# A change to a kernel

A Trainium2 kernel in raw Bass. Each change is traced through the code before it is run; then its result is given, and at the end why.

## The inputs

From the reference program:

~~~python
kernel_name = 'mk_seq_preln_d1_jaxref_r8_fcc31f'
_drawn_inputs = setup_inputs
def setup_inputs(seed: int=0):
    np.random.seed(seed)
    _w = jnp.asarray
    def _L0_attn_setup():
        import jax, jax.numpy as jnp
        import numpy as np
        B, T, C = (64, 32, 128)
        N_HEAD, HEAD_SIZE, KV_RANK = (16, 64, 128)
        BLOCK_SIZE = 32
        key = jax.random.key(seed)
        ks = jax.random.split(key, 5)
        HD = N_HEAD * HEAD_SIZE
        def init(k, shape):
            fan_in = shape[0]
            bound = 1.0 / np.sqrt(fan_in)
            return jax.random.uniform(k, shape, jnp.float32, -bound, bound)
        return {'x': jax.random.normal(ks[0], (B, T, C), jnp.float32), 'w_kv_down': init(ks[1], (C, KV_RANK)), 'w_kv_up': init(ks[2], (KV_RANK, 2 * HD)), 'w_q': init(ks[3], (C, HD)), 'w_out': init(ks[4], (HD, C))}
    _L0_attn_in = _L0_attn_setup()
    def _L0_ffn_setup():
        import jax, jax.numpy as jnp
        import numpy as np
        D_MODEL = 128
        HIDDEN = 512
        NUM_EXPERTS = 8
        TOP_K = 2
        DEPTH = 12
        DEPTH_SCALE = 1.0 / np.sqrt(DEPTH)
        key = jax.random.key(seed)
        k_x, k_r, k_g, k_u, k_d = jax.random.split(key, 5)
        s_in = 1.0 / np.sqrt(D_MODEL)
        s_hid = 1.0 / np.sqrt(HIDDEN)
        return {'x': jax.random.normal(k_x, (2, 256, D_MODEL), dtype=jnp.float32), 'Wr': jax.random.normal(k_r, (D_MODEL, NUM_EXPERTS), dtype=jnp.float32) * s_in, 'Wg': jax.random.normal(k_g, (NUM_EXPERTS, D_MODEL, HIDDEN), dtype=jnp.float32) * s_in, 'Wu': jax.random.normal(k_u, (NUM_EXPERTS, D_MODEL, HIDDEN), dtype=jnp.float32) * s_in, 'Wd': jax.random.normal(k_d, (NUM_EXPERTS, HIDDEN, D_MODEL), dtype=jnp.float32) * s_hid}
    _L0_ffn_in = _L0_ffn_setup()
    _d = {'L0_attn_x': _L0_attn_in['x'], 'L0_attn_w_kv_down': _L0_attn_in['w_kv_down'], 'L0_attn_w_kv_up': _L0_attn_in['w_kv_up'], 'L0_attn_w_q': _L0_attn_in['w_q'], 'L0_attn_w_out': _L0_attn_in['w_out'], 'L0_ffn_Wr': _L0_ffn_in['Wr'], 'L0_ffn_Wg': _L0_ffn_in['Wg'], 'L0_ffn_Wu': _L0_ffn_in['Wu'], 'L0_ffn_Wd': _L0_ffn_in['Wd']}
    _x0 = _d['L0_attn_x']
    _d['L0_attn_x'] = jax.random.normal(jax.random.fold_in(jax.random.key(seed), 1), (8, 512, 128), dtype=_x0.dtype)
    del _x0
    return _d
def setup_inputs(seed=0):
    import zlib
    import numpy as np
    out = dict(_drawn_inputs(seed))
    spreads = {}
    factors = {'L0_attn_w_q': 6.597}
    for name, (base, spread) in spreads.items():
        noise = np.random.default_rng([zlib.crc32(name.encode()), seed]).standard_normal(out[name].shape)
        drawn = base * np.exp(spread * noise) if base else spread * noise
        out[name] = jnp.asarray(drawn.astype(out[name].dtype))
    for name, factor in factors.items():
        out[name] = (out[name] * factor).astype(out[name].dtype)
    return out
~~~

## The kernel

This version passes the check below. Parts that the changes do not touch are left out, as marked.

~~~python
from contextlib import ExitStack
import numpy as np
import concourse.bass as bass
from concourse import mybir
F32 = mybir.dt.float32
F32R = mybir.dt.float32r
BF16 = mybir.dt.bfloat16
I32 = mybir.dt.int32
U32 = mybir.dt.uint32
ALU = mybir.AluOpType
ACT = mybir.ActivationFunctionType
AX = mybir.AxisListType
P = 128
B, T, C = 8, 512, 128
NT = T // P
NH, HD = 16, 64
NP = NH // 2
R = 128
NTOK = B * T
TILES = NTOK // P
RING = 4
E, HID, K = 8, 512, 2
HC = HID // P
STEPS = B * NP
REGION = NTOK
XB = 4
FILLS = NP
ORDER = [1, 0, 2, 3]
POS = {i: k for k, i in enumerate(ORDER)}
ROW = C + 2
SLOTS = (NTOK * K + E * (P - 1)) // P
TURNS, LEFT = divmod(SLOTS, RING)
SCALE = HD ** -0.5
DEPTH_SCALE = 12 ** -0.5
EPS = 1e-5
MASKED = -1e30
BIG = 3e38
RANK_COL, TOTAL_COL = 64, 128
FAR = 2 * NTOK
def seen(eng, sem, count):
    if not isinstance(count, int) or count > 0:
        eng.wait_ge(sem, count)
def before(m, q):
    return (m, q - 1) if q else (m - 1, RING - 1)
def after(m, q):
    return (m, q + 1) if q < RING - 1 else (m + 1, 0)
def layer(nc, x, w_down, w_up, w_q, w_out, Wr, Wg, Wu, Wd, out):
    ctx = ExitStack()
    with ctx:
        def sb(name, shape, dt=F32):
            return ctx.enter_context(nc.sbuf_tensor(name, shape, dt))
        def sem(name):
            return ctx.enter_context(nc.semaphore(name))
        rows_dram = nc.dram_tensor("routed_rows", [E * REGION + P, ROW], F32).ap()
        X = sb("X", [P, TILES, C])
        XT = sb("XT", [P, 2, NTOK], F32R)
# ... lines 57 to 60 left out
        prob = sb("prob", [P, 2 * 1280])
        PT = sb("PT", [P, 2, NT, NT, P])
# ... lines 63 to 86 left out
        ones_bf = sb("ones_bf", [P, P], BF16)
        const_i = sb("const_i", [P, P], I32)
        expert_id = sb("expert_id", [P, NT, E])
        slot_id = sb("slot_id", [P, SLOTS])
# ... lines 91 to 99 left out
        weight = sb("weight", [P, K, NT])
        base = sb("base", [P, E])
        pos = sb("pos", [P, NT, E])
        picked = sb("picked", [P, K, NT, E])
        row_f = sb("row_f", [P, K, NT])
        row_i = sb("row_i", [P, K, NT], I32)
        count = sb("count", [1, E])
        count_i = sb("count_i", [1, E], I32)
        tiles_of = sb("tiles_of", [1, E])
        ends = sb("ends", [1, E])
        jump = sb("jump", [1, E])
        past, jumps = (prob[0:1, o:o + SLOTS * (E - 1)].rearrange("p (j e) -> p j e", e=E - 1) for o in (0, T))
        table_f = sb("table_f", [1, 3, SLOTS])
        table = sb("table", [1, 3, SLOTS], I32)
        landed = sb("landed", [1, RING * (TURNS + 2)])
        pad_row = sb("pad_row", [P, 1])
        gate_v = sb("gate_v", [P, 1], I32)
        gate_p = sb("gate_p", [P, RING + 1])
        meta_w = sb("meta_w", [P, RING])
        meta_row = sb("meta_row", [P, RING], I32)
        up_hi = Wb[:, :, :]
        up_lo = XT[:, :, :].rearrange("p a n -> p (a n)").rearrange("p (e n) -> p e n", e=E)
        x_in_tile = [routed[:, 0, q, :] for q in range(RING)]
        xT_tile = [xT_sb[:, q, :, :] for q in range(2)]
        silu_sb = [prob[:, q * T:(q + 1) * T] for q in range(2)]
        h_sb = [prob[:, (2 + q) * T:(3 + q) * T] for q in range(2)]
        hT_sb = [outT, xn2T]
        eo_sb = [prob[:, 4 * T + q * C:4 * T + (q + 1) * C] for q in range(2)]
        w_up_sb = W_ffn[:, 0:2, :].rearrange("p a n -> p (a n)")
        w_q_sb = W_ffn[:, 2, :]
        w_down_sb = W_ffn[:, 4, 0:R]
        Wq, Wk, Wv = ([Wb[:, a, :] for a in blocks] for blocks in ((2, 3), (6, 7), (0, 4)))
        low_ps = ctx.enter_context(nc.psum_tensor("low_ps", [P, 2 * T], F32))
        mid_ps = ctx.enter_context(nc.psum_tensor("mid_ps", [P, 2 * T], F32))
        top_ps = ctx.enter_context(nc.psum_tensor("top_ps", [P, 2 * T], F32))
        out_ps = ctx.enter_context(nc.psum_tensor("out_ps", [P, T], F32))
        post_ps = ctx.enter_context(nc.psum_tensor("post_ps", [P, T], F32))
        y_ps = low_ps[:, T:2 * T]
        g_ps = [top_ps[:, 0:T], top_ps[:, T:2 * T]]
        u_ps = [mid_ps[:, 0:T], mid_ps[:, T:2 * T]]
        eo_ps = [low_ps[:, 0:P], low_ps[:, T:T + P]]
        SCATTER_EARLY, SCATTER_LATE = {7: 0, 8: 2, 1: 4}, {7: 1, 8: 3, 1: 5, 2: 6, 3: 7}
        SPLIT_HI = [1, 5, 0, 4, 2, 6, 3, 7]
        SPLIT_AT = {2: 1, 3: 2, 5: 3, 6: 4, 7: 5, 8: 8}
        def scores_at(i, h):
            ps, o = [(mid_ps, 384), (low_ps, 0), (mid_ps, 0), (top_ps, 0)][i]
            return ps[:, h * T + o:h * T + o + P * (i + 1)]
        def p_pair(i):
            o = P * i * (i + 1)
            return prob[:, o:o + 2 * P * (i + 1)].rearrange("p (h k) -> p h k", h=2)
        def p_at(i, h):
            o = 128 * i * (i + 1) + h * 128 * (i + 1)
            return prob[:, o:o + 128 * (i + 1)]
        def pt_ps(i):
            w = P * (i + 1)
            if i == 1:
                return low_ps[:, 0:2 * w].rearrange("p (h j q) -> p h j q", h=2, q=P)
            ps, o = {0: (top_ps, 384), 2: (top_ps, 0), 3: (low_ps, 0)}[i]
            return ps[:, :].rearrange("p (h n) -> p h n", h=2)[:, :, o:o + w].rearrange("p h (j q) -> p h j q", q=P)
        def pt_sb(i):
            return PT[:, :, 0:i + 1, i, :]
        def chunk_of(n):
            return n // NP, (n % NP) // NT, n % NT
        x_in = [sem(f"x_in{k}") for k in range(B)]
        w_in = sem("w_in")
        wo_in = sem("wo_in")
        consts = sem("consts")
        S = {n: sem(n) for n in (
            "stats_a", "aggr_a", "rstd_a", "xn_done", "xT_ready", "xThi_done", "xTlo_done",
            "wdT_ready", "wdT_copied", "kv_ready", "whi_done", "wlo_done",
            "qk_ready", "qk_copied", "v_ready", "v_copied", "s_ready", "max_done", "exp_done", "inv_done", "norm_done",
            "t0_ready", "t1_ready", "t2_ready", "t3_ready", "t0_copied", "t1_copied", "t2_copied", "t3_copied",
            "y_ready", "y_copied", "out_ready",
            "outT_copied", "outT_ready", "x2_done", "stats2", "rstd2", "xn2_done", "xn2T_ready", "xn2T_copied", "rows_copied",
            "logits_ready", "routing", "chosen_done", "gap_done", "gap_exp_done", "ranks_ready", "rows_done", "rows_written", "dest_done", "base_set", "gated",
            "wr_in", "zero_tile", "ffn_up_in", "ffn_down_in", "table_done", "tabling", "split_hi", "split_lo",
            "x_tile_in0", "x_tile_in1", "x_tile_in2", "x_tile_in3", "x_tile_T", "x_hi", "x_lo", "meta_done", "g_ready", "u_ready", "silu_done", "h_done",
            "hT_ready", "hT_copied", "eo_ready", "eo_done", "eo_out0", "eo_out1", "eo_out2", "eo_out3", "x_out")}
        block = ctx.enter_context(nc.Block())
        @block.sync
        def _(sp):
            def load_x(b):
                sp.dma_start(X[:, b * NT:(b + 1) * NT, :],
                             x[b * T:(b + 1) * T, :].rearrange("(t p) c -> p t c", p=P)).then_inc(x_in[b], 16)
# ... lines 184 to 205 left out
            def load_tile(m, q):
                j = RING * m + q
                row = nc.sync.value_load(table[0:1, 1, bass.ds(j, 1)], min_val=0, max_val=E * REGION)
                src = rows_dram[bass.ds(nc.sync.snap(row), P), :]
                seen(sp, S["meta_done"], 2 * (j - RING + 1))
                sp.dma_start(x_in_tile[q], src).then_inc(S[f"x_tile_in{q}"], 16)
            for q in range(RING):
                load_tile(0, q)
# ... lines 214 to 218 left out
            for q in range(RING):
                sp.wait_ge(S[f"eo_out{q}"], 16 * (TURNS + (q < LEFT)))
        @block.gpsimd
        def _(pool):
# ... lines 223 to 226 left out
            nc.gpsimd.memset(W_dn[:, :, :, :].rearrange("p e h c -> p (e h c)")[:, 0:8 * ROW], 0.0).then_inc(S["zero_tile"], 1)
            pool.wait_ge(consts, 2)
            nc.gpsimd.affine_select(out=ident[:, :], in_=ident[:, :], compare_op=ALU.not_equal, fill=1.0,
                                    base=0, pattern=[[-1, P]], channel_multiplier=1).then_inc(consts, 1)
            nc.gpsimd.affine_select(out=mask[:, T - P:T], in_=mask[:, T - P:T], compare_op=ALU.is_ge, fill=MASKED,
                                    base=0, pattern=[[-1, P]], channel_multiplier=1).then_inc(consts, 1)
            nc.gpsimd.memset(before_bf[:, :], 0.0).then_inc(consts, 1)
            nc.gpsimd.memset(ones_bf[:, :], 1.0).then_inc(consts, 1)
            pool.wait_ge(consts, 7)
            nc.gpsimd.affine_select(out=before_bf[:, :], in_=before_bf[:, :], compare_op=ALU.is_ge, fill=1.0,
                                    base=0, pattern=[[-1, P]], channel_multiplier=1).then_inc(consts, 1)
            nc.gpsimd.iota(const_i[:, 0:NT * E], pattern=[[0, NT], [1, E]], base=0, channel_multiplier=0).then_inc(consts, 1)
            pool.wait_ge(consts, 9)
            nc.gpsimd.tensor_copy(expert_id[:, :, :].rearrange("p t e -> p (t e)"), const_i[:, 0:NT * E]).then_inc(consts, 1)
            pool.wait_ge(consts, 10)
            nc.gpsimd.iota(const_i[:, 0:SLOTS], pattern=[[1, SLOTS]], base=0, channel_multiplier=0).then_inc(consts, 1)
            pool.wait_ge(consts, 11)
            nc.gpsimd.tensor_copy(slot_id[:, :], const_i[:, 0:SLOTS]).then_inc(consts, 1)
            pool.wait_ge(consts, 12)
            nc.gpsimd.iota(const_i[:, 0:K * NT], pattern=[[0, K], [P, NT]], base=-FAR - T, channel_multiplier=1).then_inc(consts, 1)
            pool.wait_ge(consts, 13)
            nc.gpsimd.tensor_copy(dest[:, :, :].rearrange("p k t -> p (k t)"), const_i[:, 0:K * NT]).then_inc(consts, 1)
            pool.wait_ge(consts, 14)
            nc.gpsimd.iota(const_i[:, 0:E], pattern=[[0, E]], base=NTOK, channel_multiplier=1).then_inc(consts, 1)
            pool.wait_ge(consts, 15)
            nc.gpsimd.tensor_copy(pad_row[:, :], const_i[:, 0:1]).then_inc(consts, 1)
            pool.wait_ge(consts, 16)
            nc.gpsimd.iota(const_i[:, 0:RING * (TURNS + 2)], pattern=[[16, TURNS + 2], [0, RING]], base=-16, channel_multiplier=0).then_inc(consts, 1)
            pool.wait_ge(consts, 17)
            nc.gpsimd.tensor_copy(landed[:, :], const_i[0:1, 0:RING * (TURNS + 2)]).then_inc(consts, 1)
            pool.wait_ge(consts, 5)
            def pre_rstd(b):
                seen(pool, S["aggr_a"], NT * b + NT)
                nc.gpsimd.tensor_tensor(rstd_a[:, :], mv_a[:, :, 1], eps[:, :], ALU.add).then_inc(S["rstd_a"], 1)
                seen(pool, S["rstd_a"], 2 * b + 1)
                nc.gpsimd.tensor_tensor(rstd_a[:, :], rstd_a[:, :], power[:, :], ALU.pow).then_inc(S["rstd_a"], 1)
            def norm(n, i):
                seen(pool, S["inv_done"], NT * n + POS[i] + 1)
                nc.gpsimd.tensor_tensor(p_pair(i), p_pair(i),
                                        row_inv[:, i, :].unsqueeze(2).to_broadcast([P, 2, P * (i + 1)]),
                                        ALU.mult).then_inc(S["norm_done"], 1)
            def post_rstd(b):
                seen(pool, S["stats2"], 8 * b + 8)
                nc.gpsimd.tensor_tensor(rstd[:, 0:NT], mv[:, 0:NT, 1], eps[:, :], ALU.add).then_inc(S["rstd2"], 1)
                seen(pool, S["rstd2"], 2 * b + 1)
                nc.gpsimd.tensor_tensor(rstd[:, 0:NT], rstd[:, 0:NT], power[:, 0:NT], ALU.pow).then_inc(S["rstd2"], 1)
            def post_scatter(b, first, end):
                if first == 0:
                    seen(pool, S["rows_done"], b + 1)
                    nc.gpsimd.tensor_tensor(gate_p[:, RING:RING + 1], eps[:, 0:1], eps[:, 0:1], ALU.add)
                for k, t in [(k, t) for k in range(K) for t in range(NT)][first:end]:
                    nc.gpsimd.indirect_dma_start(
                        out=rows_dram, out_offset=bass.IndirectOffsetOnAxis(ap=row_i[:, k, t:t + 1], axis=0),
                        in_=routed[:, k, t, :], in_offset=None).then_inc(S["rows_written"], 16)
            def scatter_at(post, k, part):
                b = post if k > 6 else post - 1
                if b >= 0:
                    post_scatter(b, part, part + 1)
            def fill_last():
                nc.gpsimd.dma_start(rows_dram[E * REGION:E * REGION + P, :],
                                    W_dn[:, :, :, :].rearrange("p e h c -> p (e h c)")[:, 0:ROW]).then_inc(S["rows_written"], 16)
            def fill(k):
                n = E * REGION // P // 8 // FILLS
                nc.gpsimd.dma_start(
                    rows_dram[0:E * REGION, :].rearrange("(k p a r) c -> k p a (r c)", k=FILLS, p=P, a=n)[k, :, :, :],
                    W_dn[:, :, :, :].rearrange("p e h c -> p (e h c)")[:, 0:8 * ROW].unsqueeze(1).to_broadcast([P, n, 8 * ROW])
                    ).then_inc(S["rows_written"], 16)
            def step(n, k, pre=None, post=None, fills=False):
                if n:
                    norm(n - 1, 3)
                if pre is not None and k == 2:
                    pre_rstd(pre)
                if post is not None and k == 3:
                    post_rstd(post)
                if post is not None and k in SCATTER_EARLY:
                    scatter_at(post, k, SCATTER_EARLY[k])
                norm(n, 1)
                if fills and k < FILLS:
                    fill(k)
                norm(n, 0)
                if post is not None and k in SCATTER_LATE:
                    scatter_at(post, k, SCATTER_LATE[k])
                norm(n, 2)
            pre_rstd(0)
            pool.wait_ge(S["zero_tile"], 1)
            for k in range(NP + 1):
                step(k, k, pre=1, fills=True)
            fill_last()
            pool.wait_ge(S["rows_written"], 16 * (FILLS + 1))
            for m in range(1, B - 1):
                for k in range(1, NP + 1):
                    step(NP * m + k, k, pre=m + 1, post=m - 1)
            for k in range(1, NP):
                step(NP * (B - 1) + k, k, post=B - 2)
            norm(STEPS - 1, 3)
            post_scatter(B - 2, 2, 8)
            post_rstd(B - 1)
            post_scatter(B - 1, 0, 8)
            def scatter_tile(m, q):
                j = RING * m + q
                last = S[f"eo_out{(q - 1) % RING}"]
                if not isinstance(m, int):
                    pool.wait_ge(last, nc.gpsimd.value_load(table[0:1, 2, bass.ds(j, 1)], min_val=16, max_val=16 * TURNS))
                else:
                    seen(pool, last, 16 * (m + 1 if q else m))
                seen(pool, S["eo_done"], j + 1)
                nc.gpsimd.tensor_tensor(gate_p[:, q:q + 1], eps[:, 0:1], eps[:, 0:1], ALU.add)\
                    .then_inc(S["gated"], 1)
                nc.gpsimd.indirect_dma_start(
                    out=out, out_offset=bass.IndirectOffsetOnAxis(ap=meta_row[:, q:q + 1], axis=0),
                    in_=eo_sb[q % 2], in_offset=None, bounds_check=NTOK + P - 1, oob_is_err=True,
                    compute_op=ALU.add).then_inc(S[f"eo_out{q}"], 16)
            pool.wait_ge(S["table_done"], 1)
            pool.wait_ge(S["x_out"], 16 * B)
            for q in range(RING):
                scatter_tile(0, q)
            with pool.Fori(1, TURNS) as m:
                for q in range(RING):
                    scatter_tile(m, q)
            for q in range(LEFT):
                scatter_tile(TURNS, q)
        @block.scalar
        def _(act):
            act.wait_ge(S["wdT_ready"], 1)
            nc.scalar.activation(wdT[:, :], post_ps[:, 0:P], ACT.Copy).then_inc(S["wdT_copied"], 1)
            nc.scalar.activation(Wq[0], w_q_sb, ACT.Copy).then_inc(S["whi_done"], 1)
            def pre_hi(b):
                seen(act, S["xT_ready"], b + 1)
                nc.scalar.activation(XT[:, 0, b * T:(b + 1) * T], post_ps[:, :], ACT.Copy).then_inc(S["xThi_done"], 1)
            act.wait_ge(S["kv_ready"], 1)
            nc.scalar.activation(Wk[0], top_ps[:, :], ACT.Copy).then_inc(S["whi_done"], 1)
            pre_hi(0)
            act.wait_ge(S["kv_ready"], 2)
            nc.scalar.activation(Wv[0], mid_ps[:, :], ACT.Copy).then_inc(S["whi_done"], 1)
            def qk_copy(n):
                seen(act, S["qk_ready"], n + 1)
                nc.scalar.activation(qk_sb[:, :, :].rearrange("p a n -> p (a n)"), mid_ps[:, :], ACT.Copy).then_inc(S["qk_copied"], 1)
            def exps(n, i):
                for h in range(2):
                    seen(act, S["max_done"], 8 * n + 2 * POS[i] + h + 1)
                    nc.scalar.activation(p_at(i, h), p_at(i, h), ACT.Exp, bias=neg_max[:, i, h:h + 1], scale=-1.0,
                                         accum_out=row_sum[:, i, h:h + 1]).then_inc(S["exp_done"], 1)
            def t3_copy(n):
                seen(act, S["t3_ready"], n + 1)
                nc.scalar.activation(pt_sb(3), pt_ps(3), ACT.Copy).then_inc(S["t3_copied"], 1)
            def v_copy(n, half, t, bank=0):
                seen(act, S["v_ready"], n + 1)
                nc.scalar.activation(v_sb[:, half, t, :], mid_ps[:, bank * T:(bank + 1) * T], ACT.Copy).then_inc(S["v_copied"], 1)
            def step(n, k, cur=True, prev=True, nxt=True, pre=None, post=None, v=True):
                if post is not None and k == 1:
                    post_out(post)
# ... lines 378 to 396 left out
            def split_weights(k):
                act.wait_ge(S["ffn_up_in"], 32 * E)
                for e in SPLIT_HI[SPLIT_AT.get(k - 1, SPLIT_AT.get(k - 2, 0)):SPLIT_AT[k]]:
                    if e in (0, 4):
                        act.wait_ge(S["v_ready"], B * NP)
                    if e in (2, 3, 6, 7):
                        act.wait_ge(S["qk_ready"], STEPS)
                    nc.scalar.activation(up_hi[:, e, :], W_ffn[:, e, :], ACT.Copy).then_inc(S["split_hi"], 1)
            def post_out(b):
                seen(act, S["out_ready"], NP * (b + 1))
                nc.scalar.activation(outT[:, :], out_ps[:, :], ACT.Copy).then_inc(S["outT_copied"], 1)
            def post_xn2T(b):
                seen(act, S["xn2T_ready"], b + 1)
                nc.scalar.activation(xn2T[:, :], post_ps[:, :], ACT.Copy).then_inc(S["xn2T_copied"], 1)
                seen(act, S["xn2_done"], 4 * b + 4)
                nc.scalar.activation(routed[:, 1, :, 0:C], routed[:, 0, :, 0:C], ACT.Copy).then_inc(S["rows_copied"], 1)
            def post_gap(b):
                seen(act, S["gap_done"], b + 1)
                nc.scalar.activation(gap_exp[:, :], gap[:, :], ACT.Exp).then_inc(S["gap_exp_done"], 1)
# ... lines 416 to 438 left out
            def tile_xT(m, q):
                j = RING * m + q
                seen(act, S["x_tile_T"], j + 1)
                seen(act, S["u_ready"], j - 1)
                nc.scalar.activation(xT_tile[q % 2][:, 0, :], post_ps[:, 0:P], ACT.Copy).then_inc(S["x_hi"], 1)
            def tile_silu(m, q):
                j = RING * m + q
                seen(act, S["g_ready"], j + 1)
                seen(act, S["h_done"], j - 1)
                nc.scalar.activation(silu_sb[q % 2], g_ps[q % 2], ACT.Silu).then_inc(S["silu_done"], 1)
            def tile_hT(m, q):
                j = RING * m + q
                seen(act, S["hT_ready"], j + 1)
                seen(act, S["eo_ready"], j - 1)
                nc.scalar.activation(hT_sb[q % 2][:, :], out_ps[:, :], ACT.Copy).then_inc(S["hT_copied"], 1)
            def turn(m, q, first=False, last=False, drain=False):
                if not last and not drain:
                    tile_xT(*after(m, q))
                if not first:
                    tile_hT(*before(m, q))
                if not drain:
                    tile_silu(m, q)
# ... lines 461 to 470 left out
        def _(dve):
            dve.wait_ge(consts, 5)
            def pre_stats(b):
                dve.wait_ge(x_in[b], 16)
                for t in range(NT):
                    nc.vector.bn_stats(stats_a[:, t, :], X[:, NT * b + t, :])\
                        .then_inc(S["stats_a"], 1)
                seen(dve, S["stats_a"], NT * b + NT)
                for t in range(NT):
                    nc.vector.bn_aggr(mv_a[:, t, :], stats_a[:, t, :]).then_inc(S["aggr_a"], 1)
            def pre_norm(b):
                seen(dve, S["rstd_a"], 2 * b + 2)
                for t in range(NT):
                    nc.vector.tensor_scalar(xn_sb[:, t, :], X[:, NT * b + t, :],
                                            mv_a[:, t, 0:1], rstd_a[:, t:t + 1], ALU.subtract, ALU.mult).then_inc(S["xn_done"], 1)
            def pre_lo(b):
                seen(dve, S["xThi_done"], b + 1)
                o = slice(b * T, (b + 1) * T)
                nc.vector.tensor_tensor(XT[:, 1, o], post_ps[:, :], XT[:, 0, o].bitcast(F32), ALU.subtract).then_inc(S["xTlo_done"], 1)
# ... lines 490 to 494 left out
            dve.wait_ge(S["whi_done"], 2)
            nc.vector.tensor_tensor(Wk[1], top_ps[:, :], Wk[0].bitcast(F32), ALU.subtract).then_inc(S["wlo_done"], 1)
            dve.wait_ge(S["whi_done"], 3)
            nc.vector.tensor_tensor(Wv[1], mid_ps[:, :], Wv[0].bitcast(F32), ALU.subtract).then_inc(S["wlo_done"], 1)
            def maxes(n, i):
                seen(dve, S[f"t{i}_ready"], n)
                w = P * (i + 1)
                seen(dve, S["s_ready"], NT * n + max(POS[i], POS[2] if i == 0 else 0) + 1)
                for h in range(2):
                    nc.vector.tensor_tensor_reduce(out=p_at(i, h), in0=scores_at(i, h), in1=mask[:, T - w:T],
                                                   scale=-SCALE, scalar=BIG, op0=ALU.add, op1=ALU.min,
                                                   accum_out=neg_max[:, i, h:h + 1]).then_inc(S["max_done"], 1)
            def inv(n, i):
                seen(dve, S["exp_done"], 8 * n + 2 * POS[i] + 2)
                nc.vector.reciprocal(row_inv[:, i, :], row_sum[:, i, :]).then_inc(S["inv_done"], 1)
            def t_copy(n, i):
                seen(dve, S["t2_ready" if i == 0 else f"t{i}_ready"], n + 1)
                nc.vector.tensor_copy(pt_sb(i), pt_ps(i)).then_inc(S[f"t{i}_copied"], 1)
            def y_copy(n):
                seen(dve, S["y_ready"], n + 1)
                nc.vector.tensor_copy(y_sb[:, :], y_ps).then_inc(S["y_copied"], 1)
            def step(n, k, cur=True, prev=True, pre=None, post=None):
                if cur:
                    maxes(n, 1)
                    maxes(n, 0)
                    maxes(n, 2)
                    inv(n, 1)
                    maxes(n, 3)
                    inv(n, 0)
                if pre is not None:
                    if k == 1:
                        pre_stats(pre)
                    if k == 3:
                        pre_norm(pre)
                    if k == 4:
                        pre_lo(pre)
                if post is not None:
                    if k == 2:
                        post_x2(post)
# ... lines 534 to 548 left out
            def split_weights(k):
                for e in SPLIT_HI[SPLIT_AT.get(k - 1, SPLIT_AT.get(k - 2, 0)):SPLIT_AT[k]]:
                    dve.wait_ge(S["split_hi"], SPLIT_HI.index(e) + 1)
                    nc.vector.tensor_tensor(up_lo[:, e, :], W_ffn[:, e, :], up_hi[:, e, :].bitcast(F32), ALU.subtract)\
                        .then_inc(S["split_lo"], 1)
            def post_x2(b):
                seen(dve, S["outT_ready"], b + 1)
                xs = X[:, 4 * b:4 * b + 4, :].rearrange("p a c -> p (a c)")
                nc.vector.tensor_tensor(xs, post_ps[:, :], xs, ALU.add).then_inc(S["x2_done"], 1)
                seen(dve, S["x2_done"], b + 1)
                nc.vector.tensor_scalar(dest[:, :, :], dest[:, :, :], float(T), None, ALU.add).then_inc(S["dest_done"], 1)
                for t in range(NT):
                    nc.vector.bn_stats(stats[:, t, :], X[:, 4 * b + t, :])\
                        .then_inc(S["stats2"], 1)
                seen(dve, S["stats2"], 8 * b + 4)
                for t in range(NT):
                    nc.vector.bn_aggr(mv[:, t, :], stats[:, t, :]).then_inc(S["stats2"], 1)
            def post_xn2(b):
                seen(dve, S["rstd2"], 2 * b + 2)
                seen(dve, S["rows_written"], 16 * (K * NT * b + FILLS + 1))
                for t in range(NT):
                    nc.vector.tensor_scalar(routed[:, 0, t, 0:C], X[:, 4 * b + t, :],
                                            mv[:, t, 0:1], rstd[:, t:t + 1], ALU.subtract, ALU.mult).then_inc(S["xn2_done"], 1)
            ROUTING = 21
            def post_choose(b):
                def made(k):
                    seen(dve, S["routing"], ROUTING * b + k)
                def sig(ins):
                    ins.then_inc(S["routing"], 1)
# ... lines 578 to 594 left out
            def post_rows(b):
                def made(k):
                    seen(dve, S["routing"], ROUTING * b + k)
                def sig(ins):
                    ins.then_inc(S["routing"], 1)
# ... lines 600 to 619 left out
                nc.vector.tensor_copy(routed[:, :, :, C + 1], dest[:, :, :]).then_inc(S["rows_done"], 1)
            nc.vector.tensor_scalar(base[:, :], expert_id[:, 0, :], float(REGION), None, ALU.mult).then_inc(S["base_set"], 1)
            dve.wait_ge(S["base_set"], 1)
            step(0, 0, prev=False)
# ... lines 624 to 639 left out
            def tab(ins):
                tabled[0] += 1
                ins.then_inc(S["tabling"], 1)
                dve.wait_ge(S["tabling"], tabled[0])
            tab(nc.vector.scalar_tensor_tensor(count[:, :], expert_id[0:1, 0, :], float(-REGION), base[0:1, :], ALU.mult, ALU.add))
            tab(nc.vector.tensor_scalar(count_i[:, :], count[:, :], float(P - 1), None, ALU.add))
            tab(nc.vector.tensor_single_scalar(count_i[:, :], count_i[:, :], 7, op=ALU.arith_shift_right))
            tab(nc.vector.tensor_copy(tiles_of[:, :], count_i[:, :]))
            tab(nc.vector.tensor_copy(ends[:, :], tiles_of[:, :]))
            for e in range(1, E):
                tab(nc.vector.tensor_tensor(ends[:, e:e + 1], ends[:, e - 1:e], ends[:, e:e + 1], ALU.add))
            tab(nc.vector.tensor_scalar(jump[:, :], tiles_of[:, :], float(-P), float(REGION), ALU.mult, ALU.add))
            shape = [1, SLOTS, E - 1]
            tab(nc.vector.tensor_tensor(past[:, :, :], slot_id[0:1, :].unsqueeze(2).to_broadcast(shape),
                                        ends[:, 0:E - 1].unsqueeze(1).to_broadcast(shape), ALU.is_ge))
            tab(nc.vector.tensor_tensor(jumps[:, :, :], past[:, :, :], jump[:, 0:E - 1].unsqueeze(1).to_broadcast(shape), ALU.mult))
            tab(nc.vector.tensor_reduce(table_f[:, 0, :], past[:, :, :], AX.X, ALU.add))
            tab(nc.vector.tensor_reduce(table_f[:, 1, :], jumps[:, :, :], AX.X, ALU.add))
            tab(nc.vector.scalar_tensor_tensor(table_f[:, 1, :], slot_id[0:1, :], float(P), table_f[:, 1, :], ALU.mult, ALU.add))
            tab(nc.vector.tensor_scalar(table_f[:, 1, :], table_f[:, 1, :], float(E * REGION), None, ALU.min))
            tab(nc.vector.memset(table_f[:, 2, 0:1], 0.0))
            tab(nc.vector.tensor_tensor(table_f[:, 2, 1:SLOTS], table_f[:, 0, 1:SLOTS], table_f[:, 0, 0:SLOTS - 1], ALU.not_equal))
            tab(nc.vector.scalar_tensor_tensor(table_f[:, 2, :], table_f[:, 2, :], 16.0, landed[:, 3:SLOTS + 3], ALU.mult, ALU.add))
            tab(nc.vector.tensor_scalar(table_f[:, 2, :], table_f[:, 2, :], 16.0, None, ALU.max))
            nc.vector.tensor_copy(table[:, :, :], table_f[:, :, :]).then_inc(S["table_done"], 1)
            def tile_xT(m, q):
                j = RING * m + q
                seen(dve, S["x_hi"], j + 1)
                nc.vector.tensor_tensor(xT_tile[q % 2][:, 1, :], post_ps[:, 0:P], xT_tile[q % 2][:, 0, :].bitcast(F32), ALU.subtract)\
                    .then_inc(S["x_lo"], 1)
            def tile_meta(m, q):
                j = RING * m + q
                seen(dve, S[f"x_tile_in{q}"], 16 * (m + 1))
                seen(dve, S["gated"], j - RING + 1)
                seen(dve, S[f"eo_out{q}"], 16 * m)
                nc.vector.tensor_copy(meta_w[:, q:q + 1], x_in_tile[q][:, C:C + 1]).then_inc(S["meta_done"], 1)
                nc.vector.tensor_scalar(meta_row[:, q:q + 1], x_in_tile[q][:, C + 1:C + 2], float(FAR), pad_row[:, 0:1], ALU.add, ALU.min)\
                    .then_inc(S["meta_done"], 1)
            def tile_h(m, q):
                j = RING * m + q
                seen(dve, S["silu_done"], j + 1)
                seen(dve, S["u_ready"], j + 1)
                seen(dve, S["hT_ready"], j - 1)
                nc.vector.tensor_tensor(h_sb[q % 2], u_ps[q % 2], silu_sb[q % 2], ALU.mult).then_inc(S["h_done"], 1)
            def tile_eo(m, q):
                j = RING * m + q
                seen(dve, S["eo_ready"], j + 1)
                seen(dve, S["meta_done"], 2 * (j + 1))
                seen(dve, S[f"eo_out{(q - 2) % RING}"], 16 * (m + 1) if q >= 2 else 16 * m)
                nc.vector.tensor_scalar(eo_sb[q % 2], eo_ps[q % 2], meta_w[:, q:q + 1], None, ALU.mult).then_inc(S["eo_done"], 1)
            def turn(m, q, first=False, last=False, drain=False):
                if not last and not drain:
                    tile_xT(*after(m, q))
                    tile_meta(*after(m, q))
                if not drain:
                    tile_h(m, q)
                if not first:
                    tile_eo(*before(m, q))
            tile_xT(0, 0)
            tile_meta(0, 0)
            for q in range(RING):
                turn(0, q, first=(q == 0))
            with dve.Fori(1, TURNS) as m:
                for q in range(RING):
                    turn(m, q)
            for q in range(LEFT):
                turn(TURNS, q, last=(q == LEFT - 1))
            turn(TURNS, LEFT, drain=True)
        @block.tensor
        def _(pe):
            pe.wait_ge(consts, 5)
            pe.wait_ge(w_in, 48)
            nc.tensor.transpose(post_ps[:, 0:P], w_down_sb, ident[:, :]).then_inc(S["wdT_ready"], 1)
            pe.wait_ge(S["wdT_copied"], 1)
            for ps, o in ((top_ps, 0), (mid_ps, NH * HD)):
                for a in range(2):
                    last = nc.tensor.matmul(ps[:, a * T:(a + 1) * T], wdT[:, :], w_up_sb[:, o + a * T:o + (a + 1) * T], start=True, stop=True)
                last.then_inc(S["kv_ready"], 1)
            def passes(dst, ws, vs, start, stop, **kw):
                nc.tensor.matmul(dst, ws[0], vs[0], start=start, stop=False, **kw)
                nc.tensor.matmul(dst, ws[1], vs[0], start=False, stop=False, **kw)
                return nc.tensor.matmul(dst, ws[0], vs[1], start=False, stop=stop, **kw)
            def pre_T(b, x2=0):
                seen(pe, S["xn_done"], NT * b + NT)
                seen(pe, S["x2_done"], x2)
                for t in range(NT):
                    last = nc.tensor.transpose(post_ps[:, t * P:(t + 1) * P], xn_sb[:, t, :], ident[:, :])
                last.then_inc(S["xT_ready"], 1)
            def project(n, pair, b):
                seen(pe, S["xTlo_done"], b + 1)
                seen(pe, S["max_done"], 8 * (n - 1) + 6)
                for a, W in enumerate((Wq, Wk)):
                    last = passes(mid_ps[:, a * T:(a + 1) * T], [w[:, pair * P:(pair + 1) * P] for w in W],
                                  [XT[:, part, b * T:(b + 1) * T] for part in range(2)], True, True)
                last.then_inc(S["qk_ready"], 1)
            def v_chunk(n, b, half, t, bank=0):
                seen(pe, S["xTlo_done"], b + 1)
                passes(mid_ps[:, bank * T:(bank + 1) * T], [XT[:, a, b * T + t * P:b * T + (t + 1) * P] for a in range(2)],
                       [w[:, half * T:(half + 1) * T] for w in Wv], True, True).then_inc(S["v_ready"], 1)
            def scores(n, i):
                if i == 1:
                    seen(pe, S["qk_copied"], n + 1)
                    seen(pe, S["t1_copied"], n)
                    seen(pe, S["y_copied"], n - 1)
                if i == 0 and n:
                    seen(pe, S["v_copied"], min(n + 3, NP * B))
                if i == 3:
                    seen(pe, S["t0_copied"], n)
                    seen(pe, S["t2_copied"], n)
                for h in range(2):
                    d = slice(h * HD, (h + 1) * HD)
                    last = nc.tensor.matmul(scores_at(i, h), qk_sb[d, 0, i * P:(i + 1) * P], qk_sb[d, 1, 0:P * (i + 1)],
                                            start=True, stop=True)
                last.then_inc(S["s_ready"], 1)
            def transposes(n, i, cur=True):
                seen(pe, S["norm_done"], NT * n + POS[i] + 1)
                if i == 3 and cur:
                    seen(pe, S["max_done"], 8 * (n + 1) + 2)
                if i == 3 and not cur:
                    seen(pe, S["t1_copied"], n + 1)
                    seen(pe, S["y_copied"], n)
                if i == 1:
                    seen(pe, S["t3_copied"], n)
                if i == 0:
                    seen(pe, S["max_done"], 8 * n + 8)
                for h in range(2):
                    for j in range(i + 1):
                        last = nc.tensor.transpose(pt_ps(i)[:, h, j, :], p_at(i, h)[:, j * P:(j + 1) * P], ident[:, :])
                last.then_inc(S[f"t{i}_ready"], 1)
            def values(n, pair):
                seen(pe, S["t3_copied"], n + 1)
                for i in range(NT - 1):
                    seen(pe, S[f"t{i}_copied"], n + 1)
                half, o = pair // NT, pair % NT * P
                for j in range(NT):
                    for h in range(2):
                        last = nc.tensor.matmul(y_ps[h * HD:(h + 1) * HD, j * P:T], v_sb[:, half, j, o + h * HD:o + (h + 1) * HD],
                                                PT[:, h, j, j:NT, :].rearrange("p i q -> p (i q)"), start=(j == 0), stop=(j == NT - 1))
                last.then_inc(S["y_ready"], 1)
            def project_out(n, pair):
                seen(pe, S["y_copied"], n + 1)
                nc.tensor.matmul(out_ps[:, :], Wo_sb[:, pair, :], y_sb[:, :], start=(pair == 0), stop=(pair == NP - 1),
                                 skip_group_check=True).then_inc(S["out_ready"], 1)
            def step(m, k, cur=True, prev=True, nxt=True, pre=None, post=None, v=True):
                n = NP * m + k
                if cur:
                    for i in ORDER:
                        scores(n, i)
                if prev:
                    transposes(n - 1, 3, cur)
                if post is not None and k == 5:
                    post_logits(post)
                if nxt:
# ... lines 793 to 795 left out
                if v:
                    seen(pe, S["qk_copied"], n + 2)
                    v_chunk(n + 3, m + (k + 3) // NP, (k + 3) % NP // NT, (k + 3) % NT)
                if cur:
                    transposes(n, 1)
                if post is not None:
                    if k == 1:
                        post_out(post)
# ... lines 804 to 814 left out
            def post_out(b):
                seen(pe, S["outT_copied"], b + 1)
                for t in range(NT):
                    last = nc.tensor.transpose(post_ps[:, t * P:(t + 1) * P], outT[:, t * P:(t + 1) * P], ident[:, :])
                last.then_inc(S["outT_ready"], 1)
            def post_xn2T(b, pre=None):
                seen(pe, S["xn2_done"], 4 * b + 4)
                seen(pe, S["x2_done"], b + 1)
                if pre is not None:
                    seen(pe, S["xTlo_done"], pre + 1)
                for t in range(NT):
                    last = nc.tensor.transpose(post_ps[:, t * P:(t + 1) * P], routed[:, 0, t, 0:C], ident[:, :])
                last.then_inc(S["xn2T_ready"], 1)
            def post_logits(b):
                pe.wait_ge(S["wr_in"], 16)
                seen(pe, S["xn2T_copied"], b + 1)
                for t in range(NT):
                    last = nc.tensor.matmul(post_ps[:, t * E:(t + 1) * E], xn2T[:, t * P:(t + 1) * P], Wr_sb[:, :],
                                            start=True, stop=True)
                last.then_inc(S["logits_ready"], 1)
            def post_ranks(b):
                seen(pe, S["chosen_done"], b + 1)
                ranks = post_ps[:, RANK_COL:RANK_COL + NT * E].rearrange("p (t e) -> p t e", e=E)
                total = post_ps[:, TOTAL_COL:TOTAL_COL + E]
                kw = dict(skip_group_check=True)
                nc.tensor.matmul(ranks, before_bf[:, :], chosen_bf[:, :, :], start=True, stop=True, **kw)
                for t in range(NT - 1):
                    nc.tensor.matmul(ranks[:, t + 1:NT, :], ones_bf[:, :],
                                     chosen_bf[:, t:t + 1, :].to_broadcast([P, NT - 1 - t, E]), start=False, stop=True, **kw)
                for t in range(NT):
                    last = nc.tensor.matmul(total, ones_bf[:, :], chosen_bf[:, t, :], start=False, stop=True, **kw)
                last.then_inc(S["ranks_ready"], 1)
# ... lines 847 to 853 left out
            for t in range(NT):
                if t == 0:
                    pe.wait_ge(S["qk_copied"], 2)
                if t > 1:
                    pe.wait_ge(S["v_copied"], t - 1)
                v_chunk(t, 0, 0, t, t % 2)
            for i in (1, 0, 2):
# ... lines 861 to 873 left out
            def tile_xT(m, q):
                j = RING * m + q
                seen(pe, S[f"x_tile_in{q}"], 16 * (m + 1))
                seen(pe, S["x_lo"], j)
                nc.tensor.transpose(post_ps[:, 0:P], x_in_tile[q][:, 0:C], ident[:, :]).then_inc(S["x_tile_T"], 1)
            def tile_up(j, q, e, half):
                dst, o = (g_ps[q % 2], 0) if half == 0 else (u_ps[q % 2], HID)
                return passes(dst, [xT_tile[q % 2][:, a, :] for a in range(2)],
                              [w[:, bass.ds(e, 1), o:o + HID].rearrange("p a n -> p (a n)") for w in (up_hi, up_lo)], True, True)
            def tile_g(m, q, e):
                j = RING * m + q
                seen(pe, S["x_lo"], j + 1)
                seen(pe, S["h_done"], j - 1)
                tile_up(j, q, e, 0).then_inc(S["g_ready"], 1)
            def tile_u(m, q, e):
                tile_up(2 * m + q, q, e, 1).then_inc(S["u_ready"], 1)
            def tile_hT(m, q):
                j = RING * m + q
                seen(pe, S["h_done"], j + 1)
                seen(pe, S["hT_copied"], j)
                for k in range(HC):
                    last = nc.tensor.transpose(out_ps[:, k * P:(k + 1) * P], h_sb[q % 2][:, k * P:(k + 1) * P], ident[:, :])
                last.then_inc(S["hT_ready"], 1)
            def tile_down(m, q, e):
                j = RING * m + q
                seen(pe, S["hT_copied"], j + 1)
                seen(pe, S["eo_done"], j - 1)
                for k in range(HC):
                    last = nc.tensor.matmul(eo_ps[q % 2], hT_sb[q % 2][:, k * P:(k + 1) * P],
                                            W_dn[:, bass.ds(e, 1), k, :].rearrange("p a c -> p (a c)"),
                                            start=(k == 0), stop=(k == HC - 1))
                last.then_inc(S["eo_ready"], 1)
            expert_reg = [nc.tensor.alloc_register(f"expert{q}") for q in range(RING)]
            def load_expert(m, q):
                nc.tensor.reg_load(expert_reg[q], table[0:1, 0, bass.ds(RING * m + q, 1)])
            def expert(q):
                return nc.tensor.snap(expert_reg[q], min_val=0, max_val=E - 1)
            def turn(m, q, first=False, last=False, drain=False):
                if not last and not drain:
                    tile_xT(*after(m, q))
                if not first:
                    tile_hT(*before(m, q))
                if not drain:
                    e = expert(q)
                    tile_g(m, q, e)
                if not drain:
                    tile_u(m, q, e)
                if not last and not drain:
                    load_expert(*after(m, q))
                if not first:
                    tile_down(*before(m, q), expert((q - 1) % RING))
            pe.wait_ge(S["table_done"], 1)
# ... lines 926 to 934 left out
            for q in range(LEFT):
                turn(TURNS, q, last=(q == LEFT - 1))
            turn(TURNS, LEFT, drain=True)
_INS = {"L0_attn_x": (NTOK, C), "L0_attn_w_kv_down": None, "L0_attn_w_kv_up": None, "L0_attn_w_q": None,
        "L0_attn_w_out": None, "L0_ffn_Wr": None, "L0_ffn_Wg": None, "L0_ffn_Wu": None, "L0_ffn_Wd": None}
def kernel(**inputs):
    import concourse.bacc as bacc
    from concourse.bass_utils import run_bass_kernel_spmd
    nc = bacc.Bacc("TRN2", target_bir_lowering=False, num_devices=1)
    arrays, args = {}, []
    for name, shape in _INS.items():
        a = np.ascontiguousarray(inputs[name])
        a = a.reshape(shape) if shape else a
        arrays[f"in_{name}"] = a
        args.append(nc.dram_tensor(f"in_{name}", a.shape, mybir.dt.from_np(a.dtype), kind="ExternalInput").ap())
    args.append(nc.dram_tensor("out_0", (NTOK + P, C), F32, kind="ExternalOutput").ap())
    layer(nc, *args)
    r = run_bass_kernel_spmd(nc, [arrays], core_ids=[0])
    return r.results[0]["out_0"][:NTOK].reshape(B, T, C)
~~~

## The check

Each version is built for the chip and then run in the instruction-level simulator with its race detector on. The run must end, and the outputs must be finite and agree with the reference within bounds. A version can fail by a data race, a semaphore race, a deadlock, NaN or inf, wrong values, a read of memory that it has not written, or a refusal by the build. The simulator fills memory that was never written with NaN and refuses most reads of bytes that still belong to an earlier tile.

## Change 1, to the kernel above

~~~diff
--- before.py
+++ after.py
@@ -124,7 +124,7 @@
         silu_sb = [prob[:, q * T:(q + 1) * T] for q in range(2)]
         h_sb = [prob[:, (2 + q) * T:(3 + q) * T] for q in range(2)]
         hT_sb = [outT, xn2T]
-        eo_sb = [prob[:, 4 * T + q * C:4 * T + (q + 1) * C] for q in range(2)]
+        eo_sb = [prob[:, 4 * T + q * C:4 * T + (q + 1) * C] for q in range(RING)]
         w_up_sb = W_ffn[:, 0:2, :].rearrange("p a n -> p (a n)")
         w_q_sb = W_ffn[:, 2, :]
         w_down_sb = W_ffn[:, 4, 0:R]
@@ -152,9 +152,10 @@
             return prob[:, o:o + 128 * (i + 1)]
         def pt_ps(i):
             w = P * (i + 1)
-            if i == 1:
-                return low_ps[:, 0:2 * w].rearrange("p (h j q) -> p h j q", h=2, q=P)
-            ps, o = {0: (top_ps, 384), 2: (top_ps, 0), 3: (low_ps, 0)}[i]
+            if i < 2:
+                ps, o = (mid_ps, T) if i == 0 else (low_ps, 0)
+                return ps[:, o:o + 2 * w].rearrange("p (h j q) -> p h j q", h=2, q=P)
+            ps, o = {2: (top_ps, 0), 3: (low_ps, 0)}[i]
             return ps[:, :].rearrange("p (h n) -> p h n", h=2)[:, :, o:o + w].rearrange("p h (j q) -> p h j q", q=P)
         def pt_sb(i):
             return PT[:, :, 0:i + 1, i, :]
@@ -325,16 +326,17 @@
             def scatter_tile(m, q):
                 j = RING * m + q
                 last = S[f"eo_out{(q - 1) % RING}"]
-                if not isinstance(m, int):
+                seen(pool, S[f"eo_out{(q - 2) % RING}"], 16 * (m + 1) if q >= 2 else 16 * m)
+                if not isinstance(m, int) or m:
                     pool.wait_ge(last, nc.gpsimd.value_load(table[0:1, 2, bass.ds(j, 1)], min_val=16, max_val=16 * TURNS))
-                else:
-                    seen(pool, last, 16 * (m + 1 if q else m))
+                elif q:
+                    pool.wait_ge(last, 16)
                 seen(pool, S["eo_done"], j + 1)
                 nc.gpsimd.tensor_tensor(gate_p[:, q:q + 1], eps[:, 0:1], eps[:, 0:1], ALU.add)\
                     .then_inc(S["gated"], 1)
                 nc.gpsimd.indirect_dma_start(
                     out=out, out_offset=bass.IndirectOffsetOnAxis(ap=meta_row[:, q:q + 1], axis=0),
-                    in_=eo_sb[q % 2], in_offset=None, bounds_check=NTOK + P - 1, oob_is_err=True,
+                    in_=eo_sb[q], in_offset=None, bounds_check=NTOK + P - 1, oob_is_err=True,
                     compute_op=ALU.add).then_inc(S[f"eo_out{q}"], 16)
             pool.wait_ge(S["table_done"], 1)
             pool.wait_ge(S["x_out"], 16 * B)
@@ -508,7 +510,7 @@
                 seen(dve, S["exp_done"], 8 * n + 2 * POS[i] + 2)
                 nc.vector.reciprocal(row_inv[:, i, :], row_sum[:, i, :]).then_inc(S["inv_done"], 1)
             def t_copy(n, i):
-                seen(dve, S["t2_ready" if i == 0 else f"t{i}_ready"], n + 1)
+                seen(dve, S[f"t{i}_ready"], n + 1)
                 nc.vector.tensor_copy(pt_sb(i), pt_ps(i)).then_inc(S[f"t{i}_copied"], 1)
             def y_copy(n):
                 seen(dve, S["y_ready"], n + 1)
@@ -685,18 +687,17 @@
                 j = RING * m + q
                 seen(dve, S["eo_ready"], j + 1)
                 seen(dve, S["meta_done"], 2 * (j + 1))
-                seen(dve, S[f"eo_out{(q - 2) % RING}"], 16 * (m + 1) if q >= 2 else 16 * m)
-                nc.vector.tensor_scalar(eo_sb[q % 2], eo_ps[q % 2], meta_w[:, q:q + 1], None, ALU.mult).then_inc(S["eo_done"], 1)
+                nc.vector.tensor_scalar(eo_sb[q], eo_ps[q % 2], meta_w[:, q:q + 1], None, ALU.mult).then_inc(S["eo_done"], 1)
             def turn(m, q, first=False, last=False, drain=False):
                 if not last and not drain:
                     tile_xT(*after(m, q))
-                    tile_meta(*after(m, q))
                 if not drain:
                     tile_h(m, q)
                 if not first:
                     tile_eo(*before(m, q))
+                if not drain:
+                    tile_meta(m, q)
             tile_xT(0, 0)
-            tile_meta(0, 0)
             for q in range(RING):
                 turn(0, q, first=(q == 0))
             with dve.Fori(1, TURNS) as m:
@@ -743,8 +744,8 @@
                     seen(pe, S["y_copied"], n - 1)
                 if i == 0 and n:
                     seen(pe, S["v_copied"], min(n + 3, NP * B))
+                    seen(pe, S["t0_copied"], n)
                 if i == 3:
-                    seen(pe, S["t0_copied"], n)
                     seen(pe, S["t2_copied"], n)
                 for h in range(2):
                     d = slice(h * HD, (h + 1) * HD)
@@ -761,6 +762,9 @@
                 if i == 1:
                     seen(pe, S["t3_copied"], n)
                 if i == 0:
+                    seen(pe, S["qk_copied"], min(n + 2, STEPS))
+                    seen(pe, S["v_copied"], NT if n == 0 else 0)
+                if i == 2:
                     seen(pe, S["max_done"], 8 * n + 8)
                 for h in range(2):
                     for j in range(i + 1):
~~~

### Trace

1. The diff, in order.
- `eo_sb` grows from 2 to 4 slots of `prob`.
- `pt_ps(0)` moves from `top_ps` to `mid_ps[:, 512:768]`.
- `scatter_tile` gains a wait on `eo_out{(q-2)%4}`, uses the table wait for every m but 0, and reads `eo_sb[q]`.
- `t_copy(n,0)` waits on `t0_ready`, no longer `t2_ready`.
- `tile_eo` loses its `eo_out` wait and writes `eo_sb[q]`.
- `tile_meta(m,q)` moves from the turn before to the end of its own turn.
- `scores(n,0)` takes the `t0_copied` wait from `scores(n,3)`.
- `transposes(n,0)` waits on `qk_copied` and `v_copied`, and the `max_done` wait goes to i = 2.

2. `eo_sb` space. Slots start at 2048, 2176, 2304 and 2432, and the last ends at 2560. `prob` is `2 * 1280` = 2560 wide, so they fit exactly. `silu_sb` and `h_sb` end at 2048. SLOTS is 9208 // 128 = 71, so `past` and `jumps` take 497 columns each, below 1009. Attention used 2304:2560 for `p_at(3,1)`; the PE has read it with transposes long before `eo_ready` 3. No overlap is left.

3. `pt_ps(0)` bank. Width 256 fp32 fits in bank 1 of `mid_ps`. Its other users include the project output, `scores_at(0,1)` at 896:1024, `scores_at(2,1)` at 512:896, and v chunks 1 and 3 of the prelude. Later v chunks use `bank=0`. The fp32 transpose into PSUM and the VectorE read are legal.

4. Is bank 1 free when `transposes(n,0)` writes? In a middle step n = 10, `project(11)` needs `max_done` 8*10+6, so the maxes of i = 1, 0, 2 are over. The new wait `qk_copied` 12 covers ScalarE's read of that projection. `v_copy` of chunk 13 reads bank 0, another bank. At n = 0 the wait `v_copied` NT = 4 covers prelude chunk 3 in bank 1. These close.

5. What of the last step, n = 63, with no later projection? The `qk_copied` wait is 64, old news, and the `max_done` wait is gone for i = 0. `norm_done` 4*63+2 needs `norm(63,0)`, which needs `inv_done` 254. VectorE issues `maxes(n,1), maxes(n,0), maxes(n,2), inv(n,1), maxes(n,3), inv(n,0)`. Engine-attached updates fire at completion and the Trainium skill's PSUM page calls the VectorE queue strict FIFO, so the increment of `inv(63,0)` follows the reads in `maxes(63,2)`. The order stands through that chain.

6. Who writes bank 1 next? `scores(n+1,0)` waits `t0_copied` n+1 before its write at 896. `scores(n+1,2)` and `project(n+2)` follow it on the PE. After the last step, `values` waits for all `t{i}_copied`, before `tile_u` reaches `u_ps[1]`. Closed.

7. Does the earlier `t0_copied` wait deadlock? VectorE must issue `t_copy(n-1,0)` before `maxes(n,0)`. The passing `scores(n,3)` already needed that copy, and the maxes of a step are printed with no copy between them, so the copy lies ahead of all of them. On the PE, `v_chunk` already waits `qk_copied` n+2 ahead of `transposes(n,1)`, so ScalarE can supply it. No cycle.

8. `top_ps`. `scores_at(3,h)` fills both banks, and `transposes(n,2)` now waits `max_done` 8n+8 itself. `scores(n,3)` waits `t2_copied` n. The i = 0 tile is gone from there, so the `t2_ready` wait that kept VectorE off a bank under PE writes has no work left. Did it also guard `PT` against `values(n-1)`? The PE order of `values` and the VectorE order of the copies are partly left out (`step`). `t_copy(n,1)`, which overwrites bytes of the same `PT`, relies on `t1_ready` or an earlier `y_copy`; if it is issued ahead of the i = 0 copy, either covers that copy too.

9. VectorE turns. Turn j now runs `tile_xT(j+1)`, `tile_h(j)`, `tile_eo(j-1)`, `tile_meta(j)`. At j = 0 meta gives `meta_done` 2; turn 1 calls `tile_eo(0)`, which waits 2. At j = 70, `last` skips only `tile_xT`, meta brings 142, and the drain's `tile_eo(70)` waits 142. Every tile has its meta.

10. Does SP still get its release? Load j waits `meta_done` 2*(j-3), the meta of j-4. Turn j calls `tile_xT(j+1)`, whose load needs meta j-3, three turns back. `tile_xT(j)` still precedes meta j on VectorE, so the PE transpose of that input buffer is over before it is reloaded. No hang and no overwrite.

11. Who guards `eo_sb[q]`? `tile_meta(m,q)` waits `eo_out{q}` 16m before `tile_eo(m,q)`. For j = 10, m = 2, q = 2, it needs 32, that is scatters 2 and 6 done; slot 2 is then free, and `meta_row[:, 2:3]` too. The scatter's read waits `eo_done` j+1. The VectorE wait removed from `tile_eo` guarded only the former two-slot reuse.

12. Pool's new wait. j = 5 (m 1, q 1) waits `eo_out3` 16, scatter 3; j = 6 waits `eo_out0` 32, scatter 4. Each is j-2, already issued by Pool, and that semaphore has no later increment outstanding. The counts are full multiples of 16, as the DMA page requires.

13. Table wait in the tail, m = 17. Slot 2 of the table is `landed[j+3]` plus 16 on an expert change. At j = 68 that is 256 or 272. At j = 69 and 70 it is 272 unchanged, 288 changed, against `max_val=16 * TURNS` = 272. A change there needs `ends[6]` to be 69 or 70, leaving expert 7 with two slots or fewer; with about 8 tiles per expert this is remote. `landed` has 76 entries and index 73 is the last used.

14. Can two unordered tail scatters touch the same rows of `out`? Unchanged expert means scatter j-1 may be in flight. Real tokens of one expert are distinct. Surplus slots past the used tiles read zero-filled rows, whose index becomes `pad_row` = 4096+p. The used count is 64 to 71, around 68, so tiles 69 and 70 may both add to rows 4096:4224 with no wait between them. The former tail waited on j-1. The DMA page warns that unordered accumulates lose additions; here the addends have weight 0, and `[:NTOK]` drops the rows. So values are safe, while a detector that resolves rows could report it. The loop of the passing code leaves the same pair unordered only when surplus starts before slot 68, which the page cannot settle.

15. Weighing. PSUM moves, turn order and buffer reuse all close on printed lines. What remains is the possible overlap on discarded pad rows in the tail. The riskiest new access is the write of `transposes(n,0)` into `mid_ps` bank 1, closed by `seen(pe, S["qk_copied"], min(n + 2, STEPS))` and, at the end, by `inv_done`. The forecast is a pass, with a data race on the pad rows as the main alternative.

Verdict before the run: it passes the check (chance of passing: 70 in 100).

### Result

The version failed with a data race.

~~~text
RaceCondition: Single-core race (core 0)
READ(out_0) without proper synchronization with prior op WRITE(out_0) that updates eo_out3 to 272, but this READ only waited on eo_out3 >= 256. Both are SDMA packets (numbered per (queue, engine) ring, over the whole run, in the order their producers registered them): prior is packet #140 on SWDGE queue 0 (qPoolDynamic) engine 15; current is packet #141 on SWDGE queue 0 (qPoolDynamic) engine 15: same ring (engine 15), but no packet from #140 up to (not including) #141 carries DMB, and a bit on the later packet itself orders nothing before it. Remedy: DMB on the earlier packet (or one between t [cut]
Prior Instruction I-1291 :  PL DMACopy out=[dt.float32@out_0_set:[[128, 4224], [1, 128]]] in=[dt.float32@prob_set+2432:[[2560, 128], [1, 128]], dt.int32@meta_row_set+3:[[4, 128], [1, 1]], R[Pool_val_4223_1289]] queue=qPoolDynamic mode=Copy oob_is_err=True cce_op=AluOpType.add single_packet=False ant_dge_precooked=False  update:S[eo_out3]+=16
Current Instruction I-1309 :  PL DMACopy out=[dt.float32@out_0_set:[[128, 4224], [1, 128]]] in=[dt.float32@prob_set+2048:[[2560, 128], [1, 128]], dt.int32@meta_row_set:[[4, 128], [1, 1]], R[Pool_val_4223_1307]] queue=qPoolDynamic mode=Copy oob_is_err=True cce_op=AluOpType.add single_packet=False ant_dge_precooked=False  update:S[eo_out0]+=16
~~~

## Trying a fix

Step 14 found this fault, one pair earlier than its example: the prior, raising `eo_out3` to 272, is scatter 67; the current, reading `prob` at 2048, is scatter 68, whose table wait asked only 256. The message is cut. The tail must again wait for scatter j-1.

~~~diff
--- before.py
+++ after.py
@@ -328,8 +328,8 @@
                 last = S[f"eo_out{(q - 1) % RING}"]
                 seen(pool, S[f"eo_out{(q - 2) % RING}"], 16 * (m + 1) if q >= 2 else 16 * m)
-                if not isinstance(m, int) or m:
+                if not isinstance(m, int):
                     pool.wait_ge(last, nc.gpsimd.value_load(table[0:1, 2, bass.ds(j, 1)], min_val=16, max_val=16 * TURNS))
-                elif q:
-                    pool.wait_ge(last, 16)
+                else:
+                    seen(pool, last, 16 * (m + 1 if q else m))
                 seen(pool, S["eo_done"], j + 1)
                 nc.gpsimd.tensor_tensor(gate_p[:, q:q + 1], eps[:, 0:1], eps[:, 0:1], ALU.add)\
~~~

Scatter 68 now waits `eo_out3` 272, scatter 69 `eo_out0` 288 and scatter 70 `eo_out1` 288, so no two tail accumulates overlap in time. Each count belongs to a scatter already issued, so no deadlock follows, and the 272 bound on the loaded count no longer meets the tail. The run stopped near the last tiles, after the PSUM and turn changes had run; a fault hidden in the last two tiles or in a later comparison remains possible, but looks small. Chance of passing: 90 in 100.

The patched version passed the check.

The pass confirms that scatters 68 to 70 no longer race; the patched version was not run on a chip. It cures the fault and gives up the table-controlled overlap in the tail. "One pair earlier than its example" is off: 67 and 68 lie two below 69 and 70. The loop keeps the table wait, so inputs whose surplus starts before slot 68 could still race there.

## Why change 1 failed

The Trainium skill's DMA page gives the rule: an accumulate beside another access of the same bytes needs a semaphore wait. An unchanged expert's real rows are distinct, so the shared rows are pad rows; slot 67 is most likely expert 7's partly filled last tile. The literal `16 * (m + 1 if q else m)` protected the tail before.

On a chip (not run) lost additions would touch only rows that `[:NTOK]` drops, so only the checker objects.

The trace in hindsight. Step 14 found the mechanism, but named only tiles 69 and 70, and step 15 then ranked it under a pass. It took "surplus slots past the used tiles" as the only source of pad rows. A partly filled last tile has them too, so with 68 tiles used the pair 67 and 68 already collides.

Step 13 had the deciding number, 256 for j = 68, one increment of `eo_out3` short of the 272 that the old tail awaited: it covers scatter 63, not scatter 67. Step 14 noted that scatter j-1 may be in flight but did not apply this to j = 68. It also called the passing loop's exposure unsettled. That the kernel passed, with the same table wait inside the loop, suggests that no padding overlap lay there and that it began at the tail. The patched version, which changes only the tail's waits, passes and agrees with this.

"A detector that resolves rows could report it" described the failure that came, yet the verdict was a pass. The check counts a data race as a failure whatever the values, so harmless addends were no ground for 70. A count of about 68 used slots out of 71 made all-padding tail tiles likely.

Step 11 is wrong that the wait removed from `tile_eo` guarded only the two-slot reuse. Scatter j waits `eo_done` j+1, so that wait also put scatter j after scatter j-2. Pool's new wait on `eo_out{(q - 2) % RING}` keeps that order, so this error did not cause the failure.

To carry over. When a wait between accumulating scatters is loosened on the ground that real rows are distinct, compare the padding rows too, for partly filled and surplus tiles wherever they fall, in a loop or in its tail; discarded rows still race under this check.
